# A change to a kernel

A Trainium2 kernel in raw Bass. Each change is traced through the code before it is run; then its result is given, and at the end why.

## The inputs

From the reference program:

~~~python
kernel_name = 'mk_prb_d4_jaxref_r8_b8c64a'
~~~

The reference program's inputs, by name, type and shape:

~~~text
L0_attn_x: float32 [16, 256, 128]
L0_attn_norm_weight: float32 [128]
L0_attn_Wk: float32 [64, 128]
L0_attn_Wv: float32 [128, 128]
L0_attn_Wq: float32 [64, 128]
L0_attn_eta: float32 [64]
L0_attn_Wout: float32 [128, 128]
L0_ffn_W1: float32 [512, 128]
L0_ffn_b1: float32 [512]
L0_ffn_W2: float32 [128, 512]
L0_ffn_b2: float32 [128]
L1_attn_norm_g: float32 [128]
L1_attn_norm_b: float32 [128]
L1_attn_qw: float32 [128, 128]
L1_attn_kw: float32 [128, 128]
L1_attn_vw: float32 [128, 128]
L1_attn_ow: float32 [128, 128]
L1_attn_ob: float32 [128]
L1_attn_ffn_norm_g: float32 [128]
L1_attn_ffn_norm_b: float32 [128]
L1_attn_w1: float32 [256, 128]
L1_attn_b1: float32 [256]
L1_attn_w2: float32 [128, 256]
L1_attn_b2: float32 [128]
L1_ffn_gate_w: float32 [128, 4]
L1_ffn_gate_b: float32 [4]
L1_ffn_dp_w1: float32 [128, 64]
L1_ffn_dp_b1: float32 [64]
L1_ffn_dp_w2: float32 [64, 1]
L1_ffn_dp_b2: float32 [1]
L1_ffn_ew1: float32 [4, 128, 256]
L1_ffn_eb1: float32 [4, 256]
L1_ffn_ew2: float32 [4, 256, 128]
L1_ffn_eb2: float32 [4, 128]
L2_attn_mem_W: float32 [128, 128]
L2_attn_mem_b: float32 [128]
L2_attn_P: float32 [10, 128]
L2_attn_Wi: float32 [128, 128]
L2_attn_bi: float32 [128]
L2_attn_Wl1: float32 [128, 128]
L2_attn_bl1: float32 [128]
L2_attn_Wl2: float32 [128, 128]
L2_attn_bl2: float32 [128]
L2_attn_Wo: float32 [128, 128]
L2_attn_bo: float32 [128]
L2_attn_fgate: float32 [1]
L2_attn_lrate: float32 [1]
L2_attn_Wg: float32 [128, 256]
L2_attn_bg: float32 [128]
L2_attn_W1: float32 [512, 128]
L2_attn_b1: float32 [512]
L2_attn_W2: float32 [128, 512]
L2_attn_b2: float32 [128]
L2_attn_g1: float32 [128]
L2_attn_be1: float32 [128]
L2_attn_g2: float32 [128]
L2_attn_be2: float32 [128]
L2_attn_g3: float32 [128]
L2_attn_be3: float32 [128]
L2_ffn_gate: float32 [128, 8]
L2_ffn_W1: float32 [8, 128, 512]
L2_ffn_b1: float32 [8, 512]
L2_ffn_W2: float32 [8, 512, 128]
L2_ffn_b2: float32 [8, 128]
L2_ffn_Ws1: float32 [128, 512]
L2_ffn_bs1: float32 [512]
L2_ffn_Ws2: float32 [512, 128]
L2_ffn_bs2: float32 [128]
L3_attn_w_qkv: float32 [384, 128]
L3_attn_b_qkv: float32 [384]
L3_attn_w_out: float32 [128, 128]
L3_attn_b_out: float32 [128]
L3_ffn_w1: float32 [8, 128, 512]
L3_ffn_b1: float32 [8, 512]
L3_ffn_w2: float32 [8, 512, 128]
L3_ffn_b2: float32 [8, 128]
L3_ffn_gate_w: float32 [128, 8]
L3_ffn_gate_b: float32 [8]
~~~

## The kernel

This version passes the check below. Parts that the changes do not touch are left out, as marked.

~~~python
from contextlib import ExitStack
import numpy as np
import concourse.bass as bass
from concourse import mybir
ALU = mybir.AluOpType
ACT = mybir.ActivationFunctionType
F32 = mybir.dt.float32
I32 = mybir.dt.int32
BF16 = mybir.dt.bfloat16
AX = mybir.AxisListType.X
T = 4096
NB, S = 16, 256
TW = 512
NT = T // TW
C = 8
NC = S // C
EARLY = [
    ("wk", 128), ("wq", 128), ("wv", 128), ("wout", 128), ("f1", 512), ("f2", 512),
    ("q1", 128), ("k1", 128), ("v1", 128), ("o1", 128), ("w11", 256), ("w12", 256),
    ("gw1", 4), ("dw1", 64), ("dw2", 1),
]
WEIGHTS = [
# ... lines 23 to 26 left out
BIASES = [
# ... lines 28 to 35 left out
CONSTS = [
# ... lines 37 to 41 left out
ECONSTS = [("sel", 1024), ("dq", 256), ("dk", 256)]
def offsets(table):
    at, n = {}, 0
    for name, w in table:
        at[name] = (n, w)
        n += w
    return at, n
WAT, NW = offsets(WEIGHTS)
EAT, NE = offsets(EARLY + ECONSTS)
BAT, NBI = offsets(BIASES)
CAT, NCO = offsets(CONSTS)
def constants():
# ... lines 54 to 82 left out
    c["desc"] = np.tile(8.0 - np.arange(8), (128, 1))
    c["par"] = (p[:, None] // 64 == (p[None, :] // C) % 2)
    c["i40"] = np.tile(np.arange(40)[None, :], (128, 1))
    c["pcol"] = p[:, None]
    c["colr"] = np.tile(np.concatenate([(p // 8) % 4 == r for r in range(4)])[None, :], (128, 1))
    c["colr"] = np.tile(c["colr"], 1)
    return {n: np.asarray(a, np.float32) for n, a in c.items()}
class Eng:
    def __init__(self, sem):
        self.sem, self.n, self.items = sem, 0, []
    def __call__(self, fn, *waits):
        self.items.append((fn, flat(waits), True))
        self.n += 1
        return (self.sem, self.n)
    def chain(self, fn, *waits):
        return self(fn, (self.sem, self.n), *waits)
    def last(self):
        return (self.sem, self.n)
    def dma(self, fn, tok, *waits):
        self.items.append((lambda e: fn(e).then_inc(tok[0], 16), flat(waits), False))
    def play(self, eng):
        seen = {}
        for fn, waits, counted in self.items:
            for sem, v in waits:
                if v > seen.get(id(sem), 0):
                    eng.wait_ge(sem, v)
                    seen[id(sem)] = v
            r = fn(eng)
            if counted:
                r.then_inc(self.sem, 1)
def flat(waits):
    out = []
    for w in waits:
        if isinstance(w, list):
            out += flat(w)
        elif w is not None:
            out.append(w)
    return out
class Ring:
    def __init__(self, ids):
        self.idle = [(k, []) for k in ids]
        self.n = len(self.idle)
    def get(self):
        return self.idle.pop(0)
    def free(self, k, *toks):
        self.idle.append((k, list(toks)))
    def reset(self):
        assert len(self.idle) == self.n
        self.idle = [(k, []) for k, _ in sorted(self.idle)]
def pipe(gens, depth):
    gens = iter(gens)
    live = []
    while True:
        if len(live) < depth:
            g = next(gens, None)
            if g is not None:
                live.append(g)
        if not live:
            return
        for g in list(live):
            if next(g, 1) is not None:
                live.remove(g)
def program(nc, xT, early, wts, bia, con, m1, m2, m3, outT):
    with ExitStack() as ctx:
        def sb(name, shape, dt=F32):
            return ctx.enter_context(nc.sbuf_tensor(name, shape, dt))
        def sem(name):
            return ctx.enter_context(nc.semaphore(name))
        A, V, G, P, SP = (Eng(sem("s_" + n)) for n in ("act", "dve", "pool", "pe", "sp"))
        BIG = [sb(f"big{i}", [128, T]) for i in range(8)]
        WT = sb("wt", [128, NW])
        BI = sb("bi", [128, NBI])
        CO = sb("co", [128, NCO])
        MW = sb("mw", [128, 8192])
        TMP = sb("tmp", [128, 9, TW])
        SM = sb("sm", [128, 1100])
        PS = ctx.enter_context(nc.psum_tensor("ps", [128, 8, 512], F32))
        def W(n, a=0, b=None):
            if n in EAT:
                o, w = EAT[n]
                return MW[:, 2048 + o + a:2048 + o + (w if b is None else b)]
            o, w = WAT[n]
            return WT[:, o + a:o + (w if b is None else b)]
        def B(n, a=0, b=None):
            o, w = BAT[n]
            return BI[:, o + a:o + (w if b is None else b)]
        def K(n, a=0, b=None):
            if n in EAT:
                return W(n, a, b)
            o, w = CAT[n]
            return CO[:, o + a:o + (w if b is None else b)]
        smat = [0]
        def small(n):
            a = smat[0]
            smat[0] += n
            assert smat[0] <= 1100
            return SM[:, a:a + n]
        PB = Ring(range(8))
        TB = Ring(range(9))
        RST = small(32)
        RR = Ring(range(8))
        def mm(out, lhsT, rhs, start=True, stop=True):
            return lambda e: e.matmul(out, lhsT, rhs, start=start, stop=stop)
        def mms(*fs):
            def go(e):
                for f in fs:
                    r = f(e)
                return r
            return go
        def act(out, in_, f, scale=1.0, bias=None, **kw):
            if f == ACT.Copy:
                return lambda e: e.activation(out, in_, f, scale=scale, **kw)
            return lambda e: e.activation(out, in_, f, bias=K("zero")[0:out.shape[0], :] if bias is None else bias,
                                          scale=scale, **kw)
        def tt(out, a, b, op):
            return lambda e: e.tensor_tensor(out, a, b, op)
        def ts(out, a, s1, s2, op0, op1=None):
            if op1 is None:
                return lambda e: e.tensor_scalar(out, a, s1, None, op0)
            return lambda e: e.tensor_scalar(out, a, s1, s2, op0, op1)
        def stt(out, a, s, b, op0, op1):
            return lambda e: e.scalar_tensor_tensor(out=out, in0=a, scalar=s, in1=b, op0=op0, op1=op1)
        def ttr(out, a, b, acc):
            return lambda e: e.tensor_tensor_reduce(out, a, b, 1.0, 0.0, ALU.mult, ALU.add, acc)
        def red(out, a, op=ALU.add):
            return lambda e: e.tensor_reduce(out, a, AX, op)
        def rcp(out, a):
            return lambda e: e.reciprocal(out, a)
        def tr(out, a):
            n = a.shape[0]
            return lambda e: e.transpose(out, a, K("ident")[0:n, 0:n])
        def cp(out, a):
            return lambda e: e.tensor_copy(out, a)
        MU, AD, SU, MX, MN = ALU.mult, ALU.add, ALU.subtract, ALU.max, ALU.min
        def bar():
            toks = [e.last() for e in (A, V, G, P)]
            for e in (A, V, G, P):
                e.items.append((lambda eng: None, toks, False))
            for r in (PB, TB, RR):
                r.reset()
            return toks
        def sl(t):
            return slice(t * TW, (t + 1) * TW)
        s_x, s_w, s_c, s_m1, s_m2, s_m3 = (sem(n) for n in ("d_x", "d_w", "d_c", "d_m1", "d_m2", "d_m3"))
        X = BIG[1]
# ... lines 228 to 235 left out
        def rstd_gen(sq, k, eps, mean, res, floor=None, n=TW):
# ... lines 237 to 254 left out
            res.append((b, p))
        def ln_gen(src, dst, t, eps=None, gb=None, rms=False, wait=()):
            s = sl(t)
            if not rms:
                b, w = PB.get()
                p = P(mm(PS[:, b, :], K("mean"), src[:, s]), w, *wait)
                yield
                v = V(tt(dst[:, s], src[:, s], PS[:, b, :], SU), p)
# ... lines 263 to 279 left out
            if gb is not None and len(gb) == 2:
                yield
                A(act(dst[:, s], dst[:, s], ACT.Identity, bias=gb[1]), v)
        def lin_gen(t, dst, w, src, f, bias=None, scale=1.0):
            b, wt = PB.get()
            p = P(mm(PS[:, b, :], w, src[:, sl(t)]), wt)
            yield
            a = A(act(dst[:, sl(t)], PS[:, b, :], f, bias=bias, scale=scale), p)
            PB.free(b, a)
        def ffn_gen(t, src, w1, b1, nh, func, w2, fin):
            bo, wo = PB.get()
            hs = []
# ... lines 292 to 310 left out
        pipe((ln_gen(X, XN, t) for t in range(NT)), 4)
        bar()
        pipe((ln_gen(XN, XR, t, eps=K("eps6"), gb=[B("nw")], rms=True) for t in range(NT)), 4)
# ... lines 314 to 332 left out
        pipe([g for t in range(NT) for g in (phi_gen(t, KB, W("wk"), EK), phi_gen(t, Q, W("wq")),
                                              lin_gen(t, VT, W("wv"), XR, ACT.Copy))], 4)
        qs = small(8)
# ... lines 336 to 346 left out
        RND = 12582912.0
# ... lines 348 to 354 left out
        def fin0(t):
            def f(b, p):
                V(stt(X[:, sl(t)], PS[:, b, :], B("f2b"), X[:, sl(t)], AD, AD), p)
                return V.chain(tt(X[:, sl(t)], X[:, sl(t)], XN[:, sl(t)], AD))
            return f
        pipe((ffn_gen(t, XN, lambda j: W("f1", 128 * j, 128 * j + 128), lambda j: B("f1b", j, j + 1), 4, ACT.Relu,
                      lambda j: W("f2", 128 * j, 128 * j + 128), fin0(t)) for t in range(NT)), 2)
        bar()
        def cv(buf, c, r=slice(0, 128)):
            return buf[r, 128 * c:128 * c + 128]
        U = BIG[7]
        Mst = U[:, 0:1024].rearrange("p (a d) -> p a d", a=8)
        Mun = U[:, 1024:2048].rearrange("p (a d) -> p a d", a=8)
        EKBL = U[:, 2048:3072].rearrange("p (a h f) -> p a h f", a=8, h=2)
        RT = [U[:, 3072:3776].rearrange("p (j x) -> p j x", j=8), TMP[:, 0:2, :].rearrange("p a n -> p (a n)")[:, 0:704]
              .rearrange("p (j x) -> p j x", j=8)]
        EXP = TMP[:, 2:4, :].rearrange("p a n -> p (a n)")[:, 0:704].rearrange("p (j x) -> p j x", j=8)
# ... lines 372 to 377 left out
        SC = [TMP[:, 6 + i, :] for i in range(2)]
# ... lines 379 to 381 left out
        KEM = [XN[:, 256 * i:256 * i + 256].rearrange("p (k n) -> p k n", k=2) for i in range(2)]
        def sv(i):
            o = SC[i]
            return dict(ek=o[:, 0:64], kap=o[:, 64:65], eb=o[:, 65:66], vs=o[:, 66:67], c=o[:, 67:68],
                        G=o[:, 68:92], e1=o[:, 92:172], rep=o[:, 172:252], B=o[:, 252:260], F=o[:, 260:268],
                        x=o[:, 268:356], t8=o[:, 356:364], kapn=o[:, 364:365], nB=o[:, 365:373],
                        K3=o[:, 373:400], C2=o[:, 400:424], d8=o[:, 424:432], u8=o[:, 432:440])
        st = small(64)
# ... lines 390 to 412 left out
        def outer(a, n, b, m):
            return (a.rearrange("p (x y) -> p x y", y=1).broadcast_to((128, n, m)),
                    b.rearrange("p (x y) -> p x y", x=1).broadcast_to((128, n, m)))
# ... lines 416 to 518 left out
        for _ in prep(0):
# ... lines 520 to 522 left out
        P_, q_ = Pst, qst
# ... lines 524 to 662 left out
        pipe((mo_gen(b_) for b_ in range(NB)), 4)
        bar()
        X = BIG[0]
        XG, XA, QF, KF, YF = BIG[2], BIG[3], BIG[4], BIG[5], BIG[6]
        XN = BIG[1]
        pipe((ln_gen(X, XN, t) for t in range(NT)), 4)
# ... lines 669 to 673 left out
        gsc = small(32)
        def group_norm(src, dst, g_, b_):
            for n in range(NB):
                V.chain(lambda e, n=n: e.bn_stats(bst, src[:, n * S:(n + 1) * S]))
# ... lines 678 to 715 left out
        pipe([g for t in range(NT) for g in (qk_gen(t, W("q1"), QF, "dq"), qk_gen(t, W("k1"), KF, "dk"))], 3)
        bar()
        AB = BIG[7]
        KM = [AB[:, 1024 * i:1024 * i + 1024].rearrange("p (r n) -> p r n", r=4) for i in range(2)]
        VM = [AB[:, 2048 + 1024 * i:3072 + 1024 * i].rearrange("p (a r n) -> p a r n", a=2, r=4) for i in range(2)]
        KT_ = [BIG[6][:, 256 * i:256 * i + 256].rearrange("p (a n) -> p a n", a=2) for i in range(2)]
        VTK = [BIG[6][:, 512 + 256 * i:768 + 256 * i].rearrange("p (a n) -> p a n", a=2) for i in range(2)]
        SBD = [BIG[6][:, 1024 + 128 * i:1152 + 128 * i] for i in range(2)]
        YT = [BIG[6][:, 1280 + 256 * i:1536 + 256 * i] for i in range(2)]
        S1 = [BIG[6][:, 1792 + 1024 * i:2816 + 1024 * i].rearrange("p (a r n) -> p a r n", a=2, r=4) for i in range(2)]
        setfree = [[], []]
# ... lines 727 to 789 left out
        pipe((ret_gen(n) for n in range(NB)), 2)
        bar()
        group_norm(XA, XG, B("fg1"), B("fb1"))
        def fin1(t):
            def f(b, p):
                v = V(stt(X[:, sl(t)], PS[:, b, :], B("b12"), X[:, sl(t)], AD, AD), p)
                return V.chain(tt(X[:, sl(t)], X[:, sl(t)], XA[:, sl(t)], AD))
            return f
# ... lines 798 to 800 left out
        R = [BIG[7][:, 256 * i:256 * i + 256] for i in range(8)]
        def r3(ap, n):
            return ap[:, 0:32 * n].rearrange("p (b e) -> p b e", e=n)
        def bc(ap, n):
            return ap.rearrange("p (b e) -> p b e", e=1).broadcast_to((128, 32, n))
        def logits(wt, n, bias, dst):
            p = P(mms(*[mm(PS[:, 0, n * k:n * k + n], XN[:, 128 * k:128 * k + 128], wt) for k in range(32)]))
            if bias is None:
                V.chain(cp(dst[:, 0:32 * n], PS[:, 0, 0:32 * n]), p)
            else:
                V.chain(tt(r3(dst, n), r3(PS[:, 0, :], n),
                           bias.rearrange("p (b e) -> p b e", b=1).broadcast_to((128, 32, n)), AD), p)
        def softmax8(lg, n, tmp):
            m, z = small(32), small(32)
            V.chain(red(m, r3(lg, n), MX))
            V.chain(tt(r3(lg, n), r3(lg, n), bc(m, n), SU))
            a = A(act(lg[:, 0:32 * n], lg[:, 0:32 * n], ACT.Exp), V.last())
            V.chain(red(z, r3(lg, n)), a)
            V.chain(rcp(z, z))
            V.chain(tt(r3(lg, n), r3(lg, n), bc(z, n), MU))
        def moe(n, nh, w1, b1, func, w2, b2, wtok, waits):
            def gen(t, e_):
                b, w = PB.get()
# ... lines 824 to 829 left out
                PB.free(b, a0)
                def fin(bo, p):
                    v = V(stt(TMP[:, kb, :], PS[:, bo, :], b2(e_), TMP[:, kb, :], AD, MU), p, a0)
                    v2 = V.chain(tt(X[:, sl(t)], X[:, sl(t)], TMP[:, kb, :], AD))
                    TB.free(kb, v2)
                    return v
# ... lines 836 to 890 left out
        pipe((ln_gen(X, XN, t) for t in range(NT)), 4)
# ... lines 892 to 894 left out
        def xt_gen(k, dst):
            b, w = PB.get()
            p = P(mms(*[tr(PS[:, b, 128 * j:128 * j + 128], XN[:, 128 * (k + j):128 * (k + j) + 128])
                        for j in range(4)]), w)
            yield
            a = A(act(dst[:, 128 * k:128 * k + 512], PS[:, b, :], ACT.Copy), p)
            PB.free(b, a)
        pipe((xt_gen(4 * k, XT) for k in range(8)), 2)
        bar()
        d_idx = nc.dram_tensor("d_idx", (4096,), mybir.dt.uint32).ap()
        d_xt = nc.dram_tensor("d_xt", (4096, 136), F32).ap()
        d_acc = nc.dram_tensor("d_acc", (4096, 128), F32).ap()
        d_xs = nc.dram_tensor("d_xs", (5120, 128), F32).ap()
        d_ys = nc.dram_tensor("d_ys", (5120, 128), F32).ap()
# ... lines 909 to 913 left out
        IX = small(32).bitcast(mybir.dt.uint32)
        def views(a, n, b, m):
            return (a[:, 0:n].rearrange("p (x y) -> p x y", y=1).broadcast_to((128, n, m)),
                    b.rearrange("p (x y) -> p x y", x=1).broadcast_to((128, n, m)))
# ... lines 918 to 922 left out
        V.chain(lambda e: e.memset(thr, 0.0))
        def b32(ap):
            return ap.rearrange("p (b e) -> p b e", b=1).broadcast_to((128, 32, 8))
        for bit in range(29, -1, -1):
# ... lines 927 to 934 left out
        def prefix(m, out, tmp):
            p = P(mms(mm(PS[:, 0, 0:256], K("lt"), m), mm(PS[:, 0, 256:512], K("one"), m)), V.last())
            V.chain(cp(tmp, PS[:, 0, 256:512]), p)
            x, y = tmp, out
            for sh in (1, 2, 4, 8, 16):
                V.chain(cp(y[:, 0:8 * sh], x[:, 0:8 * sh]))
                V.chain(tt(y[:, 8 * sh:256], x[:, 8 * sh:256], x[:, 0:256 - 8 * sh], AD))
                x, y = y, x
            V.chain(tt(x, x, PS[:, 0, 256:512], SU))
            V.chain(tt(out, x, PS[:, 0, 0:256], AD))
# ... lines 945 to 961 left out
        OH = BIG[4][:, :].bitcast(BF16).rearrange("p (x n) -> p x n", n=32)
        OL = BIG[5][:, :].bitcast(BF16).rearrange("p (x v n) -> p x v n", v=2, n=16)
        V.chain(tt(OH, *views(ph, 256, K("i40", 0, 32), 32), ALU.is_equal))
        LO = BIG[6][:, 0:2048].bitcast(BF16).rearrange("p (x n) -> p x n", n=16)
# ... lines 966 to 975 left out
        IDX = BIG[6][:, 2048:2048 + 32].bitcast(mybir.dt.uint32).rearrange("p (h l) -> p h l", h=2)
# ... lines 977 to 1006 left out
        def gx(e_):
            return BIG[3][:, 544 * e_:544 * e_ + 544] if e_ < 7 else BIG[7][:, 0:544]
        def experts2():
            YO = [BIG[5][:, 512 * i:512 * i + 512] for i in range(8)]
            def gen(e_):
# ... lines 1012 to 1035 left out
                kk, aa = hs[3]
                p = P(mm(PS[:, bo, :], MW[:, 4096 + 512 * e_ + 384:4096 + 512 * e_ + 512], TMP[:, kk, :],
                         start=False, stop=True), aa)
                TB.free(kk, p)
                yield
                k, w = TB.get()
                a = A(act(TMP[:, k, :], PS[:, bo, :], ACT.Identity, bias=B("m2b2", e_, e_ + 1)), p, w)
                yield
                p = P(mms(*[tr(PS[:, bo, 128 * q:128 * q + 128], TMP[:, k, 128 * q:128 * q + 128]) for q in range(4)]), a)
                TB.free(k, p)
                yield
                for q in range(4):
                    v = V(ts(YO[e_][:, 128 * q:128 * q + 128], PS[:, bo, 128 * q:128 * q + 128],
                             gx(e_)[:, 136 * q + 128 + e_:136 * q + 129 + e_], None, MU), p)
                PB.free(bo, v)
                before = (s_s[e_ - 1], 64) if e_ else (s_z, 64)
                for q in range(4):
                    c = 4 * e_ + q
                    src = YO[e_][:, 128 * q:128 * q + 128]
                    G.dma(lambda e, src=src, c=c: e.indirect_dma_start(
                        d_acc, bass.IndirectOffsetOnAxis(ap=IX[:, c:c + 1], axis=0), src, None, compute_op=AD),
                        (s_s[e_], 0), v, before)
            pipe((gen(e_) for e_ in range(8)), 2)
            s_a = sem("d_a")
            SP.dma(lambda e: e.dma_start(BIG[6][:, :].rearrange("p (b d) -> p b d", b=32),
                                         d_acc.rearrange("(b p) d -> p b d", p=128)), (s_a, 16), (s_s[7], 64), bar())
            for k in range(8):
                b, w = PB.get()
                p = P(mms(*[tr(PS[:, b, 128 * q:128 * q + 128], BIG[6][:, 512 * k + 128 * q:512 * k + 128 * q + 128])
                            for q in range(4)]), w, (s_a, 16))
                v = V(tt(X[:, 512 * k:512 * k + 512], X[:, 512 * k:512 * k + 512], PS[:, b, :], AD), p)
                PB.free(b, v)
        XP = DG[0:32, 0:2048].rearrange("p (b d) -> p b d", b=16)
        for q_ in range(4):
            b, w = PB.get()
            p = P(mms(*[tr(PS[0:32, b, 128 * j:128 * j + 128],
                           XN[:, 256 * (4 * q_ + j) + 96:256 * (4 * q_ + j) + 128]) for j in range(4)]), w)
            a = A(act(XP[:, 4 * q_:4 * q_ + 4, :], PS[0:32, b, :].rearrange("p (b d) -> p b d", b=4), ACT.Copy), p)
            PB.free(b, a)
        bar()
        wm, wz = small(32), small(32)
        SCL = 128 ** -0.5
        def win_gen(k):
            half = k % 2
            nk = 160 if half else 128
            q0 = 128 * k
            b, w = PB.get()
            p = P(mm(PS[:, b, 0:nk], XN[:, q0:q0 + 128], XN[:, q0 + 128 - nk:q0 + 128]), w)
            yield
            kt, w = TB.get()
            sc_ = TMP[:, kt, 0:nk]
            v = V(stt(sc_, PS[:, b, 0:nk], SCL, K("band") if half else K("band0"), MU, AD), p, w)
            PB.free(b, v)
            v = V.chain(red(wm[:, k:k + 1], sc_, MX))
            v = V.chain(ts(wm[:, k:k + 1], wm[:, k:k + 1], -1.0, None, MU))
            yield
            a = A(act(sc_, sc_, ACT.Exp, bias=wm[:, k:k + 1], accum_out=wz[:, k:k + 1]), v)
            yield
            v = V(rcp(wz[:, k:k + 1], wz[:, k:k + 1]), a)
            v = V.chain(ts(sc_, sc_, wz[:, k:k + 1], None, MU))
            yield
            b, w = PB.get()
            fs = [tr(PS[:, b, 0:128], sc_[:, nk - 128:nk])]
            if half:
                fs.append(tr(PS[0:32, b, 128:256], sc_[:, 0:32]))
            p = P(mms(*fs), v, w)
            yield
            a = A(act(TMP[:, kt, 256:384], PS[:, b, 0:128], ACT.Copy), p)
            if half:
                a = A(act(TMP[0:32, kt, 384:512], PS[0:32, b, 128:256], ACT.Copy), p)
            yield
            fs = [mm(PS[:, b, 256:384], XT3[:, k, :], TMP[:, kt, 256:384], stop=not half)]
            if half:
                fs.append(mm(PS[:, b, 256:384], XP[:, k // 2, :], TMP[0:32, kt, 384:512], start=False))
            p = P(mms(*fs), a)
            TB.free(kt, p)
            yield
            v = V(tt(X1[:, q0:q0 + 128], PS[:, b, 256:384], XN[:, q0:q0 + 128], AD), p)
            PB.free(b, v)
        pipe((win_gen(k) for k in range(32)), 4)
        bar()
        pipe((ln_gen(X1, X1, t, gb=[B("g21"), B("be21")]) for t in range(NT)), 4)
        bar()
        def kn_gen(src, dst, n0, n):
            k, w = TB.get()
            a = A(act(TMP[:, k, 0:n], src[:, n0:n0 + n], ACT.Square), w)
            yield
            res = []
            yield from rstd_gen(a, k, None, False, res, 1e-12, n)
            b, p = res[0]
            v = V(tt(dst[:, n0:n0 + n], src[:, n0:n0 + n], PS[:, b, 0:n], MU), p)
            PB.free(b, v)
        pk = small(50)
# ... lines 1129 to 1131 left out
        bim = small(1)
        V(tt(bim, B("memb"), B("bi"), SU))
        bar()
        DF = DG
        def mem_gen(kn, kp, h1, h2, df, n0, n):
            s = slice(n0, n0 + n)
            b, w = PB.get()
            p = P(mm(PS[:, b, 0:n], W("wi"), kn[:, s]), w)
            yield
            k, w = TB.get()
            a = A(act(TMP[:, k, 0:n], PS[:, b, 0:n], ACT.Identity, bias=B("bi")), p, w)
            PB.free(b, a)
            yield
            b, w = PB.get()
            p = P(mm(PS[:, b, 0:n], W("wl1"), TMP[:, k, 0:n]), a, w)
            yield
            k2, w = TB.get()
            a = A(act(TMP[:, k2, 0:n], PS[:, b, 0:n], ACT.Silu, bias=B("bl1")), p, w)
            PB.free(b, a)
            yield
            b, w = PB.get()
            p = P(mm(PS[:, b, 0:n], W("wl2"), TMP[:, k2, 0:n]), a, w)
            TB.free(k2, p)
            yield
            a = A(act(h2[:, s], PS[:, b, 0:n], ACT.Silu, bias=B("bl2")), p)
            PB.free(b, a)
            yield
            b, w = PB.get()
            p = P(mm(PS[:, b, 0:n], W("memT"), h2[:, s]), a, w)
            yield
            v = V(stt(df[:, s], PS[:, b, 0:n], B("memb"), TMP[:, k, 0:n], AD, SU), p)
            PB.free(b, v)
            TB.free(k, v)
# ... lines 1165 to 1169 left out
        PB = Ring(range(7))
        def gr_gen(k, n, h2, df):
            s = slice(128 * k, 128 * k + n)
            b, w = PB.get()
            p = P(mms(tr(PS[0:n, b, 0:128], h2[:, s]),
                      tr(PS[0:n, b, 128:256], df[:, s])), w)
            yield
            kt, w = TB.get()
            a = A(act(TMP[0:n, kt, 0:256], PS[0:n, b, 0:256], ACT.Copy), p, w)
            PB.free(b, a)
            yield
            last = n != 128
            p = P(mm(PS[:, 7, 0:128], TMP[0:n, kt, 0:128], TMP[0:n, kt, 128:256], start=(k == 0 and not last), stop=last), a)
            TB.free(kt, p)
        pipe([gr_gen(k, 128, H2, DF) for k in range(32)] + [gr_gen(0, 10, ph2, pdf)], 3)
        wnew = TMP[:, 8, 0:128]
# ... lines 1186 to 1192 left out
        PB = Ring(range(8))
        TB = Ring(range(8))
        MO = KN
        def mo2_gen(t):
# ... lines 1197 to 1200 left out
            k, w = TB.get()
            a = A(act(TMP[:, k, :], PS[:, b, :], ACT.Identity, bias=B("memb")), p, w)
            PB.free(b, a)
            yield
            b, w = PB.get()
            p = P(mm(PS[:, b, :], W("wo2"), TMP[:, k, :]), a, w)
            yield
            a = A(act(MO[:, s], PS[:, b, :], ACT.Identity, bias=B("bo2")), p)
            PB.free(b, a)
            yield
# ... lines 1211 to 1213 left out
            yield
            a = A(act(TMP[:, k, :], PS[:, b, :], ACT.Sigmoid, bias=B("bg")), p)
            PB.free(b, a)
            yield
            v = V(tt(DG[:, s], X1[:, s], MO[:, s], SU), a)
            v = V.chain(tt(DG[:, s], DG[:, s], TMP[:, k, :], MU))
            TB.free(k, v)
# ... lines 1221 to 1223 left out
        pipe((mo2_gen(t) for t in range(NT)), 3)
        bar()
        TB = Ring(range(9))
        X2 = DG
        pipe((ln_gen(DG, X2, t, gb=[B("g22"), B("be22")]) for t in range(NT)), 4)
        bar()
        def fin2(t):
            def f(b, p):
                return V(stt(H1[:, sl(t)], PS[:, b, :], B("b22"), X2[:, sl(t)], AD, AD), p)
            return f
# ... lines 1234 to 1236 left out
        pipe((ln_gen(H1, H1, t, gb=[B("g23"), B("be23")]) for t in range(NT)), 4)
        bar()
        fetch2()
        def fin2s(t):
            def f(b, p):
                v = V(stt(X[:, sl(t)], PS[:, b, :], B("bs2"), X[:, sl(t)], AD, AD), p)
                return V.chain(tt(X[:, sl(t)], X[:, sl(t)], H1[:, sl(t)], AD))
            return f
# ... lines 1245 to 1248 left out
        mw_free = bar()
        SP.dma(lambda e: e.dma_start(MW[:, :], m3), (s_m3, 16), mw_free, (s_m2, 16))
        pipe((ln_gen(X, XN, t) for t in range(NT)), 4)
        bar()
        XU = BIG[5]
# ... lines 1254 to 1259 left out
        p3 = r3(R[0], 8)
        V.chain(red(m, p3, MX))
        V.chain(tt(p3, p3, bc(m, 8), ALU.is_equal))
        V.chain(tt(p3, p3, K("desc").rearrange("p (b e) -> p b e", b=1).broadcast_to((128, 32, 8)), MU))
        V.chain(red(m, p3, MX))
        V.chain(tt(p3, p3, bc(m, 8), ALU.is_equal))
        SCR = BIG[7][:, 3072:4096]
# ... lines 1267 to 1269 left out
        EXI, IXP = SCR[:, 600:640].bitcast(I32), IX
        V.chain(red(cnt, R[0].rearrange("p (b e) -> p e b", e=8)))
        p = P(mm(PS[:, 1, 0:8], K("one"), cnt), V.last())
        V.chain(ts(e1, PS[:, 1, 0:8], 127.0, None, AD), p)
        V.chain(cp(nt.bitcast(I32), e1))
        V.chain(ts(e1.bitcast(I32), nt.bitcast(I32), 7, None, ALU.arith_shift_right))
        V.chain(cp(nt, e1.bitcast(I32)))
        V.chain(cp(e1, nt))
        x, y = e1, e2
        for sh in (1, 2, 4):
            V.chain(cp(y[:, 0:sh], x[:, 0:sh]))
            V.chain(tt(y[:, sh:8], x[:, sh:8], x[:, 0:8 - sh], AD))
            x, y = y, x
        pre, tot = R[1], R[2]
        prefix(R[0], pre, tot)
        V.chain(tt(y, x, nt, SU))
        V.chain(ts(y, y, 128.0, None, MU))
        V.chain(tt(r3(pre, 8), r3(pre, 8), b32(y), AD))
        V.chain(tt(pre, pre, R[0], MU))
        V.chain(red(m, r3(pre, 8)))
        vix = V.chain(cp(IXP, m))
        for k in range(32):
            G.dma(lambda e, k=k: e.indirect_dma_start(
                d_xs, bass.IndirectOffsetOnAxis(ap=IXP[:, k:k + 1], axis=0), XU3[:, k, :], None),
                (s_sx, 0), vix, A.last(), (s_zx, 80))
        V.chain(tt(oh, *views(K("i40"), 40, x, 8), ALU.is_ge))
        V.chain(red(expf, oh))
        V.chain(ts(expf, expf, 7.0, None, MN))
        V.chain(cp(EXI, expf))
        V.chain(tt(oh, *views(expf, 40, K("i40", 0, 8), 8), ALU.is_equal))
        V.chain(ts(ohT, expf, K("pcol"), None, ALU.is_equal))
        pr4 = TMP[:, 0:3, :].rearrange("p a n -> p (a n)")[:, 0:1280].rearrange("p (i j e) -> p i j e", j=4, e=8)
        V.chain(tt(pr4, oh.rearrange("p i (j e) -> p i j e", j=1).broadcast_to((128, 40, 4, 8)),
                   B("m3b1").rearrange("p (i e j) -> p i j e", i=1, e=8).broadcast_to((128, 40, 4, 8)), MU))
        V.chain(red(b1t, pr4))
        bar()
        XSA, XSB = BIG[6], BIG[7][:, 2048:3072]
        xs3 = d_xs.rearrange("(i p) d -> p i d", p=128)
        ys3 = d_ys.rearrange("(i p) d -> p i d", p=128)
        def tile(i):
            return XSA[:, 128 * i:128 * i + 128] if i < 32 else XSB[:, 128 * (i - 32):128 * (i - 31)]
        for g_ in range(5):
            sbv = (XSA[:, 1024 * g_:1024 * g_ + 1024] if g_ < 4 else XSB).rearrange("p (i d) -> p i d", i=8)
            SP.dma(lambda e, g_=g_, sbv=sbv: e.dma_start(sbv, xs3[:, 8 * g_:8 * g_ + 8, :]), (s_lx[g_], 16), (s_sx, 512))
        QF, KF, VF, CF = BIG[2], BIG[3], BIG[4], BIG[5]
        pipe([g for t in range(NT) for g in (lin_gen(t, QF, W("qkv", 0, 128), XN, ACT.Identity, bias=B("bqkv", 0, 1)),
                                              lin_gen(t, KF, W("qkv", 128, 256), XN, ACT.Identity, bias=B("bqkv", 1, 2)))], 4)
        VF3 = VF[:, :].rearrange("p (b d) -> p b d", b=32)
        def v3_gen(k):
            b, w = PB.get()
            p = P(mms(*[mm(PS[:, b, 128 * j:128 * j + 128], XN[:, 128 * (k + j):128 * (k + j) + 128], W("qkv", 256, 384))
                        for j in range(4)]), w)
            yield
            v = V(tt(VF3[:, k:k + 4, :], PS[:, b, :].rearrange("p (b d) -> p b d", b=4),
                     B("bv3").rearrange("p (b d) -> p b d", b=1).broadcast_to((128, 4, 128)), AD), p)
            PB.free(b, v)
        pipe((v3_gen(4 * k) for k in range(8)), 2)
        bar()
        def e3_gen(i):
            b, w = PB.get()
            p = P(tr(PS[:, b, 0:128], tile(i)), w, (s_lx[i // 8], 16), (s_m3, 16))
            yield
            k, w = TB.get()
            a = A(act(TMP[:, k, 0:128], PS[:, b, 0:128], ACT.Copy), p, w)
            yield
            def first(e, k=k, b=b):
                x = e.value_load(EXI[0:1, i:i + 1], min_val=0, max_val=7)
                return e.matmul(PS[:, b, :], TMP[:, k, 0:128], MW[:, bass.ds(x * 512, 512)], start=True, stop=True)
            p = P(first, a)
            TB.free(k, p)
            yield
            k, w = TB.get()
            v = V(cp(TMP[:, k, :], PS[:, b, :]), p, w)
            yield
            p = P(mms(*[tr(PS[:, b, 128 * j:128 * j + 128], TMP[:, k, 128 * j:128 * j + 128]) for j in range(4)]), v)
            yield
            for j in range(4):
                if j % 4 == 3:
                    v = V(ts(TMP[:, k, 384:512], PS[:, b, 384:512], b1t[:, i, 3:4], 0.0, AD, MX), p, a)
                else:
                    a = A(act(TMP[:, k, 128 * j:128 * j + 128], PS[:, b, 128 * j:128 * j + 128], ACT.Relu,
                              bias=b1t[:, i, j:j + 1]), p)
            PB.free(b, a, v)
            yield
            b, w = PB.get()
            def second(e, k=k, b=b):
                x = e.value_load(EXI[0:1, i:i + 1], min_val=0, max_val=7)
                e.matmul(PS[:, b, 0:128], ohT[:, i:i + 1].broadcast_to((128, 128)), W("b2r"), start=True, stop=False)
                for j in range(4):
                    r = e.matmul(PS[:, b, 0:128], TMP[:, k, 128 * j:128 * j + 128],
                                 MW[:, bass.ds(x * 512 + (4096 + 128 * j), 128)], start=False, stop=(j == 3))
                return r
            p = P(second, a, v, w)
            TB.free(k, p)
            yield
            v = V(cp(tile(i), PS[:, b, 0:128]), p)
            PB.free(b, v)
            if i % 8 == 7:
                g_ = i // 8
                sbv = (XSA[:, 1024 * g_:1024 * g_ + 1024] if g_ < 4 else XSB).rearrange("p (i d) -> p i d", i=8)
                SP.dma(lambda e: e.dma_start(ys3[:, 8 * g_:8 * g_ + 8, :], sbv), (s_wy, 16 * g_ + 16), v)
        pipe((e3_gen(i) for i in range(40)), 4)
        for e_ in (A, V, G, P):
            e_.items.append((lambda eng: None, [(s_wy, 80)], False))
        bar()
        YG = BIG[1][:, :].rearrange("p (b d) -> p b d", b=32)
        def y3_gather(k):
            G.dma(lambda e: e.indirect_dma_start(
                YG[:, k, :], None, d_ys, bass.IndirectOffsetOnAxis(ap=IXP[:, k:k + 1], axis=0)), (s_gy, 0), (s_wy, 80))
        EN = CF
        esum = small(8)
        def en_gen(t):
            k, w = TB.get()
            a = A(act(TMP[:, k, :], QF[:, sl(t)], ACT.Square), w)
            yield
            b, w = PB.get()
            p = P(mm(PS[:, b, :], K("s8"), TMP[:, k, :]), a, w)
            TB.free(k, p)
            yield
            a = A(act(EN[:, sl(t)], PS[:, b, :], ACT.Sqrt, accum_out=esum[:, t:t + 1]), p)
            PB.free(b, a)
        pipe((en_gen(t) for t in range(NT)), 3)
        bar()
        et = small(2)
        V(red(et[:, 0:1], esum))
        p = P(mm(PS[:, 0, 0:1], K("one"), et[:, 0:1]), V.last())
        V(ts(et[:, 1:2], PS[:, 0, 0:1], 0.1 / (128.0 * T), None, MU), p)
        V.chain(ts(EN[:, :], EN[:, :], et[:, 1:2], None, ALU.is_gt))
        V.chain(tt(KF[:, :], KF[:, :], EN[:, :], MU))
        bar()
        ISQ = float(np.float32(1.0) / np.sqrt(np.float32(8.0)))
        QM = [BIG[6][:, 1024 * i:1024 * i + 1024].rearrange("p (r n) -> p r n", r=4) for i in range(2)]
        VM = [BIG[6][:, 2048 + 1024 * i:3072 + 1024 * i].rearrange("p (a r n) -> p a r n", a=2, r=4) for i in range(2)]
        PP = [BIG[7][:, 512 * i:512 * i + 512].rearrange("p (a n) -> p a n", a=2) for i in range(8)]
        PTT = [BIG[5][:, 512 * i:512 * i + 512].rearrange("p (a n) -> p a n", a=2) for i in range(8)]
        prg = Ring(range(8))
        ptr = Ring(range(8))
        mxr = Ring(range(8))
        mx = small(16)
        ZZ = [small(32) for _ in range(2)]
        setfree = [[], []]
        con_ = {}
        def at_gen(n, h_):
            i = n % 2
            c0 = n * S
            g_, r = h_ // 4, h_ % 4
            r32 = slice(32 * g_, 32 * g_ + 32)
            if h_ == 0:
                w0 = setfree[i]
                vq = [V(ts(QM[i][:, q, :], QF[:, c0:c0 + S], K("rm", q, q + 1), None, MU), w0) for q in range(4)]
                gv = [G(tt(VM[i][:, h], VF3[:, 2 * n + h, :].rearrange("p (r n) -> p r n", r=1).broadcast_to((128, 4, 128)),
                           K("colr").rearrange("p (r n) -> p r n", r=4), MU), w0) for h in range(2)]
                y3_gather(2 * n)
                y3_gather(2 * n + 1)
                con_[n] = (vq, gv, w0) + PB.get()
            vq, gv, w0, bo, wo = con_[n]
            b, w = PB.get()
            p = P(mms(*[mm(PS[:, b, 256 * h:256 * h + 256], QM[i][r32, r, 128 * h:128 * h + 128],
                           KF[r32, c0:c0 + S]) for h in range(2)]), vq, w)
            yield
            m_, wm_ = mxr.get()
            mm_ = mx[:, 2 * m_:2 * m_ + 2]
            v = V(red(mm_, PS[:, b, :].rearrange("p (h n) -> p h n", h=2), MX), p, wm_)
            v = V.chain(ts(mm_, mm_, -ISQ, None, MU))
            yield
            kp, wp = prg.get()
            for h in range(2):
                a = A(act(PP[kp][:, h, :], PS[:, b, 256 * h:256 * h + 256], ACT.Exp, scale=ISQ,
                          bias=mm_[:, h:h + 1], accum_out=ZZ[i][:, 16 * h + h_:16 * h + h_ + 1]), v, wp, w0)
            mxr.free(m_, a)
            PB.free(b, a)
            yield
            b, w = PB.get()
            p = P(mms(*[tr(PS[:, b, 256 * jh + 128 * ih:256 * jh + 128 * ih + 128],
                           PP[kp][:, ih, 128 * jh:128 * jh + 128]) for jh in range(2) for ih in range(2)]), a, w)
            prg.free(kp, p)
            yield
            kt, wt = ptr.get()
            f = PTT[kt]
            if r % 2:
                a2 = A(act(f, PS[:, b, :].rearrange("p (a n) -> p a n", a=2), ACT.Copy), p, wt)
            else:
                a2 = V(cp(f, PS[:, b, :].rearrange("p (a n) -> p a n", a=2)), p, wt)
            PB.free(b, a2)
            yield
            py = P(mms(*[mm(PS[r32, bo, 0:256], VM[i][:, jh, r, r32], PTT[kt][:, jh, :],
                            start=(r == 0 and jh == 0), stop=(r == 3 and jh == 1)) for jh in range(2)]), a2, gv, wo)
            ptr.free(kt, py)
            if h_ < 15:
                return
            yield
            k2, w2 = TB.get()
            v = V(rcp(ZZ[i], ZZ[i]), a)
            v = V.chain(cp(TMP[:, k2, 0:256].rearrange("p (a d) -> p a d", d=8),
                           ZZ[i].rearrange("p (a d) -> p a d", d=1).broadcast_to((128, 32, 8))), w2)
            k, w = TB.get()
            a = A(act(TMP[:, k, 0:256], PS[:, bo, 0:256], ACT.Copy), py, w)
            p = P(mms(*[mm(PS[:, bo, 128 * h:128 * h + 128], TMP[:, k2, 128 * h:128 * h + 128], K("ident"))
                        for h in range(2)]), v, a)
            TB.free(k2, p)
            yield
            v = V(tt(TMP[:, k, 0:256], TMP[:, k, 0:256], PS[:, bo, 0:256], MU), p)
            yield
            p = P(mm(PS[:, bo, 0:256], W("w3o"), TMP[:, k, 0:256]), v)
            TB.free(k, p)
            yield
            v = V(stt(X[:, c0:c0 + S], PS[:, bo, 0:256], B("bo3"), X[:, c0:c0 + S], AD, AD), p)
            PB.free(bo, v)
            setfree[i] = [v, py, p]
        pipe((at_gen(n, h_) for n in range(NB) for h_ in range(16)), 6)
        bar()
        for k in range(8):
            b, w = PB.get()
            p = P(mms(*[tr(PS[:, b, 128 * q:128 * q + 128], YG[:, 4 * k + q, :]) for q in range(4)]), w, (s_gy, 512))
            v = V(tt(X[:, 512 * k:512 * k + 512], X[:, 512 * k:512 * k + 512], PS[:, b, :], AD), p)
            PB.free(b, v)
        done = bar()
        s_o = sem("d_o")
        SP.dma(lambda e: e.dma_start(outT, X[:, :]), (s_o, 16), done)
        SP.items.append((lambda eng: None, [(s_o, 16)], False))
        block = ctx.enter_context(nc.Block())
        @block.sync
        def _(e):
            SP.play(e)
        @block.scalar
        def _(e):
            A.play(e)
        @block.vector
        def _(e):
            V.play(e)
        @block.gpsimd
        def _(e):
            G.play(e)
        @block.tensor
        def _(e):
            P.play(e)
def kernel(**inp):
    import concourse.bacc as bacc
    from concourse.bass_utils import run_bass_kernel_spmd as run
    f = {k: np.asarray(v) for k, v in inp.items()}
    def pad(a):
        out = np.zeros((128, a.shape[1]), np.float32)
        out[:a.shape[0]] = a
        return out
    def blocks(a):
        n = a.shape[0] // 128
        return a.reshape(n, 128, a.shape[1]).transpose(1, 0, 2).reshape(128, -1)
    def col(a):
        return a.reshape(-1, 128).T
    def row(a):
        return np.broadcast_to(a.reshape(1, -1), (128, a.size))
    L0, L1, L2, L3 = "L0_attn_", "L1_attn_", "L2_attn_", "L3_attn_"
    w = dict(
        wk=np.concatenate([f[L0 + "Wk"].T] * 2, 1), wq=np.concatenate([f[L0 + "Wq"].T] * 2, 1), wv=f[L0 + "Wv"].T,
        wout=f[L0 + "Wout"].T, f1=f["L0_ffn_W1"].T, f2=blocks(f["L0_ffn_W2"].T),
        q1=f[L1 + "qw"].T, k1=f[L1 + "kw"].T, v1=f[L1 + "vw"].T, o1=f[L1 + "ow"].T, w11=f[L1 + "w1"].T,
        w12=blocks(f[L1 + "w2"].T), gw1=f["L1_ffn_gate_w"], dw1=f["L1_ffn_dp_w1"], dw2=pad(f["L1_ffn_dp_w2"]),
        wi=f[L2 + "Wi"].T, wl1=f[L2 + "Wl1"].T, wl2=f[L2 + "Wl2"].T, memT=f[L2 + "mem_W"].T, wo2=f[L2 + "Wo"].T,
        wg=blocks(f[L2 + "Wg"].T), w21=f[L2 + "W1"].T, w22=blocks(f[L2 + "W2"].T), gw2=f["L2_ffn_gate"],
        ws1=f["L2_ffn_Ws1"], ws2=blocks(f["L2_ffn_Ws2"]), pT=f[L2 + "P"].T,
        qkv=f[L3 + "w_qkv"].T, w3o=f[L3 + "w_out"].T, gw3=f["L3_ffn_gate_w"],
        b2r=pad(f["L3_ffn_b2"]))
    b = dict(
# ... lines 1533 to 1538 left out
        memb=col(f[L2 + "mem_b"]), bi=col(f[L2 + "bi"]), bl1=col(f[L2 + "bl1"]), bl2=col(f[L2 + "bl2"]),
        bo2=col(f[L2 + "bo"]), fgate=row(f[L2 + "fgate"]), lrate=row(f[L2 + "lrate"]), bg=col(f[L2 + "bg"]),
        b21=col(f[L2 + "b1"]), b22=col(f[L2 + "b2"]), g21=col(f[L2 + "g1"]), be21=col(f[L2 + "be1"]),
        g22=col(f[L2 + "g2"]), be22=col(f[L2 + "be2"]), g23=col(f[L2 + "g3"]), be23=col(f[L2 + "be3"]),
# ... lines 1543 to 1545 left out
        gb3=row(f["L3_ffn_gate_b"]), bv3=row(f[L3 + "b_qkv"][256:384]))
    def moe(w1, w2):
        e = w1.shape[0]
        return np.concatenate([w1.transpose(1, 0, 2).reshape(128, -1),
                               w2.reshape(e, -1, 128, 128).transpose(2, 0, 1, 3).reshape(128, -1)], 1)
    c = constants()
    arrays = {
        "xT": f["L0_attn_x"].reshape(NB, NC, C, 128).transpose(3, 1, 0, 2).reshape(128, T),
        "early": np.concatenate([w[n] for n, _ in EARLY] + [c[n] for n, _ in ECONSTS], 1),
        "wts": np.concatenate([w[n] for n, _ in WEIGHTS], 1),
# ... lines 1556 to 1563 left out
    args = [nc.dram_tensor(k, v.shape, F32, kind="ExternalInput").ap() for k, v in arrays.items()]
    args.append(nc.dram_tensor("outT", (128, T), F32, kind="ExternalOutput").ap())
    program(nc, *args)
    r = run(nc, [arrays], core_ids=[0])
    return np.ascontiguousarray(r.results[0]["outT"].T).reshape(NB, S, 128)
~~~

## The check

Each version is built for the chip and then run in the instruction-level simulator with its race detector on. The run must end, and the outputs must be finite and agree with the reference within bounds. A version can fail by a data race, a semaphore race, a deadlock, NaN or inf, wrong values, a read of memory that it has not written, or a refusal by the build. The simulator fills memory that was never written with NaN and refuses most reads of bytes that still belong to an earlier tile.

## Change 1, to the kernel above

~~~diff
--- before.py
+++ after.py
@@ -1398,85 +1398,144 @@
         V.chain(tt(KF[:, :], KF[:, :], EN[:, :], MU))
         bar()
         ISQ = float(np.float32(1.0) / np.sqrt(np.float32(8.0)))
-        QM = [BIG[6][:, 1024 * i:1024 * i + 1024].rearrange("p (r n) -> p r n", r=4) for i in range(2)]
-        VM = [BIG[6][:, 2048 + 1024 * i:3072 + 1024 * i].rearrange("p (a r n) -> p a r n", a=2, r=4) for i in range(2)]
-        PP = [BIG[7][:, 512 * i:512 * i + 512].rearrange("p (a n) -> p a n", a=2) for i in range(8)]
-        PTT = [BIG[5][:, 512 * i:512 * i + 512].rearrange("p (a n) -> p a n", a=2) for i in range(8)]
-        prg = Ring(range(8))
+        def half(buf, i):
+            return buf[:, 2048 * i:2048 * i + 2048].bitcast(BF16).rearrange("p (h n) -> p h n", h=16)
+        sets = [(half(MW, 0), half(MW, 1)), (half(MW, 2), half(MW, 3)), (half(BIG[5], 0), half(BIG[5], 1))]
+        PTT = [BIG[6][:, 512 * i:512 * i + 512].rearrange("p (a n) -> p a n", a=2) for i in range(8)]
+        AT = BIG[7]
+        PQ = [[AT[:, 768 * i + 384 * j:768 * i + 384 * j + 384].bitcast(BF16).rearrange("p (a n) -> p a n", a=3)
+               for j in range(2)] for i in range(2)]
+        V9 = [AT[:, 1536 + 288 * i:1824 + 288 * i].rearrange("p (a h d) -> p a h d", a=2, d=9) for i in range(2)]
+        RES = AT[:, 2112:2368]
+        M3 = [AT[:, 2368 + 128 * i:2496 + 128 * i].bitcast(BF16) for i in range(2)]
+        MXB = [AT[:, 2624 + 48 * i:2672 + 48 * i].bitcast(BF16).rearrange("p (a k h) -> p a k h", a=2, h=16)
+               for i in range(2)]
+        MX_ = [AT[:, 2720 + 32 * i:2752 + 32 * i].rearrange("p (a h) -> p a h", a=2) for i in range(2)]
+        MXR = AT[:, 2784:2816].rearrange("p (a h) -> p a h", a=2)
+        IDB = AT[:, 2816:2880].bitcast(BF16)
+        ZR = [AT[:, 2880 + 32 * i:2912 + 32 * i].rearrange("p (a h) -> p a h", a=2) for i in range(2)]
+        d_pt = nc.dram_tensor("d_pt", (NB, 2, 3, 128, 256), BF16).ap()
+        d_mr = nc.dram_tensor("d_mr", (NB, 48, 256), BF16).ap()
+        s_pw, s_st, s_mw, s_mr = ([sem(f"d_{n_}{i}") for i in range(2)] for n_ in ("pw", "st", "mw", "mr"))
+        V(cp(IDB, K("ident")))
+        for q_, k_ in sets:
+            V(lambda e, k_=k_: e.memset(k_[32:64], 1.0))
+        for i in range(2):
+            V(lambda e, i=i: e.memset(V9[i], 1.0))
+        bar()
         ptr = Ring(range(8))
-        mxr = Ring(range(8))
-        mx = small(16)
-        ZZ = [small(32) for _ in range(2)]
-        setfree = [[], []]
-        con_ = {}
+        v9free, setdone, maxtok, scored, bld = [[], []], {}, {}, {}, {}
+        QROW = (0, 0, 0, 1, 1, 2)
+        KROW = (0, 1, 2, 0, 1, 0)
+        def build(n):
+            i, st_ = n % 2, sets[n % 3]
+            c0 = n * S
+            k_ = n // 2
+            for j, src in ((0, QF), (1, KF)):
+                x_ = src[:, c0:c0 + S]
+                pq = PQ[i][j]
+                G.chain(cp(pq[:, 0, :], x_), *([(s_pw[i], 32 * k_)] if k_ else []))
+                G.chain(tt(RES, x_, pq[:, 0, :], SU))
+                G.chain(cp(pq[:, 1, :], RES))
+                G.chain(tt(RES, RES, pq[:, 1, :], SU))
+                g = G.chain(cp(pq[:, 2, :], RES))
+                SP.dma(lambda e, j=j, pq=pq: e.dma_start(d_pt[n, j].rearrange("a p n -> p a n"), pq), (s_pw[i], 0), g)
+            for j, rows in ((0, QROW), (1, KROW)):
+                for t, part in enumerate(rows):
+                    SP.dma(lambda e, j=j, t=t, part=part: e.dma_start(
+                        st_[j][8 * t:8 * t + 8], d_pt[n, j, part].rearrange("(h d) n -> d h n", d=8)),
+                        (s_st[i], 0), (s_pw[i], 32 * k_ + 32), setdone.get(n - 3), scored.get(n - 2))
+            bld[n] = (s_st[i], 192 * k_ + 192)
+        def max_gen(n, h_):
+            i = n % 2
+            qs, ks = sets[n % 3]
+            b, w = PB.get()
+            p = P(mms(*[mm(PS[:, b, 256 * a_:256 * a_ + 256], qs[0:48, h_, 128 * a_:128 * a_ + 128], ks[0:48, h_, :])
+                        for a_ in range(2)]), bld[n], w)
+            if h_ == 15:
+                scored[n] = p
+            yield
+            v = V(red(MX_[i][:, :, h_], PS[:, b, :].rearrange("p (h n) -> p h n", h=2), MX), p)
+            PB.free(b, v)
+            if h_ < 15:
+                return
+            yield
+            V.chain(ts(MX_[i], MX_[i], -1.0, None, MU))
+            V.chain(cp(MXB[i][:, :, 0, :], MX_[i]), maxtok.get(n - 2))
+            V.chain(tt(MXR, MX_[i], MXB[i][:, :, 0, :], SU))
+            V.chain(cp(MXB[i][:, :, 1, :], MXR))
+            V.chain(tt(MXR, MXR, MXB[i][:, :, 1, :], SU))
+            v = V.chain(cp(MXB[i][:, :, 2, :], MXR))
+            b, w = PB.get()
+            p = P(mms(*[mm(PS[0:48, b, 128 * a_:128 * a_ + 128], MXB[i][:, a_].rearrange("p k h -> p (k h)"), IDB)
+                        for a_ in range(2)]), v, w)
+            yield
+            k_ = n // 2
+            v = V(cp(M3[i][0:48, :], PS[0:48, b, 0:256]), p, *([(s_mw[i], 16 * k_)] if k_ else []))
+            PB.free(b, v)
+            maxtok[n] = p
+            SP.dma(lambda e: e.dma_start(d_mr[n], M3[i][0:48, :]), (s_mw[i], 0), v)
+            SP.dma(lambda e: e.dma_start(qs[48:51].rearrange("p h n -> p (h n)"),
+                                         d_mr[n].rearrange("(k h) n -> k (h n)", k=3)),
+                   (s_mr[i], 0), (s_mw[i], 16 * k_ + 16), setdone.get(n - 2))
         def at_gen(n, h_):
             i = n % 2
             c0 = n * S
-            g_, r = h_ // 4, h_ % 4
-            r32 = slice(32 * g_, 32 * g_ + 32)
+            qs, ks = sets[n % 3]
             if h_ == 0:
-                w0 = setfree[i]
-                vq = [V(ts(QM[i][:, q, :], QF[:, c0:c0 + S], K("rm", q, q + 1), None, MU), w0) for q in range(4)]
-                gv = [G(tt(VM[i][:, h], VF3[:, 2 * n + h, :].rearrange("p (r n) -> p r n", r=1).broadcast_to((128, 4, 128)),
-                           K("colr").rearrange("p (r n) -> p r n", r=4), MU), w0) for h in range(2)]
+                if n + 2 < NB:
+                    build(n + 2)
                 y3_gather(2 * n)
                 y3_gather(2 * n + 1)
-                con_[n] = (vq, gv, w0) + PB.get()
-            vq, gv, w0, bo, wo = con_[n]
-            b, w = PB.get()
-            p = P(mms(*[mm(PS[:, b, 256 * h:256 * h + 256], QM[i][r32, r, 128 * h:128 * h + 128],
-                           KF[r32, c0:c0 + S]) for h in range(2)]), vq, w)
-            yield
-            m_, wm_ = mxr.get()
-            mm_ = mx[:, 2 * m_:2 * m_ + 2]
-            v = V(red(mm_, PS[:, b, :].rearrange("p (h n) -> p h n", h=2), MX), p, wm_)
-            v = V.chain(ts(mm_, mm_, -ISQ, None, MU))
-            yield
-            kp, wp = prg.get()
-            for h in range(2):
-                a = A(act(PP[kp][:, h, :], PS[:, b, 256 * h:256 * h + 256], ACT.Exp, scale=ISQ,
-                          bias=mm_[:, h:h + 1], accum_out=ZZ[i][:, 16 * h + h_:16 * h + h_ + 1]), v, wp, w0)
-            mxr.free(m_, a)
+                g = G(cp(V9[i][:, :, :, 0:8], VF3[:, 2 * n:2 * n + 2, :].rearrange("p a (h d) -> p a h d", d=8)), v9free[i])
+                con_[n] = (g,) + PB.get()
+            g, bo, wo = con_[n]
+            b, w = PB.get()
+            p = P(mms(*[mm(PS[:, b, 256 * jh:256 * jh + 256], ks[0:51, h_, 128 * jh:128 * jh + 128], qs[0:51, h_, :])
+                        for jh in range(2)]), (s_mr[i], 16 * (n // 2) + 16), w)
+            yield
+            kt, wt = ptr.get()
+            a = A(act(PTT[kt], PS[:, b, :].rearrange("p (a n) -> p a n", a=2), ACT.Exp, scale=ISQ), p, wt)
             PB.free(b, a)
             yield
-            b, w = PB.get()
-            p = P(mms(*[tr(PS[:, b, 256 * jh + 128 * ih:256 * jh + 128 * ih + 128],
-                           PP[kp][:, ih, 128 * jh:128 * jh + 128]) for jh in range(2) for ih in range(2)]), a, w)
-            prg.free(kp, p)
-            yield
-            kt, wt = ptr.get()
-            f = PTT[kt]
-            if r % 2:
-                a2 = A(act(f, PS[:, b, :].rearrange("p (a n) -> p a n", a=2), ACT.Copy), p, wt)
-            else:
-                a2 = V(cp(f, PS[:, b, :].rearrange("p (a n) -> p a n", a=2)), p, wt)
-            PB.free(b, a2)
-            yield
-            py = P(mms(*[mm(PS[r32, bo, 0:256], VM[i][:, jh, r, r32], PTT[kt][:, jh, :],
-                            start=(r == 0 and jh == 0), stop=(r == 3 and jh == 1)) for jh in range(2)]), a2, gv, wo)
+            py = P(mms(*[mm(PS[:, bo, 144 * ih + 9 * h_:144 * ih + 9 * h_ + 9], PTT[kt][:, jh, 128 * ih:128 * ih + 128],
+                            V9[i][:, jh, h_, :], start=(jh == 0), stop=(jh == 1)) for ih in range(2) for jh in range(2)]),
+                   a, g, wo)
             ptr.free(kt, py)
             if h_ < 15:
                 return
-            yield
-            k2, w2 = TB.get()
-            v = V(rcp(ZZ[i], ZZ[i]), a)
-            v = V.chain(cp(TMP[:, k2, 0:256].rearrange("p (a d) -> p a d", d=8),
-                           ZZ[i].rearrange("p (a d) -> p a d", d=1).broadcast_to((128, 32, 8))), w2)
+            v9free[i] = [py]
+            setdone[n] = py
+            yield
+            c9 = PS[:, bo, 0:288].rearrange("p (a h d) -> p a h d", a=2, d=9)
+            v = V(rcp(ZR[i], c9[:, :, :, 8]), py)
             k, w = TB.get()
-            a = A(act(TMP[:, k, 0:256], PS[:, bo, 0:256], ACT.Copy), py, w)
-            p = P(mms(*[mm(PS[:, bo, 128 * h:128 * h + 128], TMP[:, k2, 128 * h:128 * h + 128], K("ident"))
-                        for h in range(2)]), v, a)
-            TB.free(k2, p)
-            yield
-            v = V(tt(TMP[:, k, 0:256], TMP[:, k, 0:256], PS[:, bo, 0:256], MU), p)
-            yield
-            p = P(mm(PS[:, bo, 0:256], W("w3o"), TMP[:, k, 0:256]), v)
+            c8 = TMP[:, k, 0:256].rearrange("p (a h d) -> p a h d", a=2, d=8)
+            v = V.chain(tt(c8, c9[:, :, :, 0:8],
+                           ZR[i].rearrange("p a (h d) -> p a h d", d=1).broadcast_to((128, 2, 16, 8)), MU), w)
+            yield
+            p = P(mms(*[tr(PS[:, bo, 128 * a_:128 * a_ + 128], TMP[:, k, 128 * a_:128 * a_ + 128]) for a_ in range(2)]), v)
+            yield
+            a = A(act(TMP[:, k, 256:512], PS[:, bo, 0:256], ACT.Copy), p)
+            yield
+            p = P(mm(PS[:, bo, 0:256], W("w3o"), TMP[:, k, 256:512]), a)
             TB.free(k, p)
             yield
             v = V(stt(X[:, c0:c0 + S], PS[:, bo, 0:256], B("bo3"), X[:, c0:c0 + S], AD, AD), p)
             PB.free(bo, v)
-            setfree[i] = [v, py, p]
-        pipe((at_gen(n, h_) for n in range(NB) for h_ in range(16)), 6)
+        con_ = {}
+        build(0)
+        build(1)
+        def order():
+            for h_ in range(16):
+                yield max_gen(0, h_)
+            for n in range(NB):
+                for h_ in range(16):
+                    yield at_gen(n, h_)
+                    if n + 1 < NB and h_ < 8:
+                        yield max_gen(n + 1, 2 * h_)
+                        yield max_gen(n + 1, 2 * h_ + 1)
+        pipe(order(), 6)
         bar()
         for k in range(8):
             b, w = PB.get()
~~~

### Trace

1. The diff by hunk.
 - `QM`, `VM`, `PP`, `prg`, `mxr`, `ZZ` and `setfree` go. `sets` brings three bf16 (query, key) pairs: MW columns 0:4096, MW 4096:8192, and BIG[5]. `PTT` moves to BIG[6]; `AT` is BIG[7] columns 0:2944.
 - New DRAM `d_pt` and `d_mr`, and eight semaphores `s_pw`, `s_st`, `s_mw`, `s_mr`, two of each.
 - V sets up `IDB`, `k_[32:64]` and `V9`, then `bar()`.
 - `build(n)`: G splits QF and KF into three bf16 parts, and SP sends them through `d_pt` into `sets[n % 3]`.
 - `max_gen`: scores, row maxima, and their three-way split through `d_mr` into `qs[48:51]`.
 - `at_gen`: transposed scores with K=51, Exp, a product with `V9` into bank `bo`, normalising, projection.
 - `order()` interleaves; `pipe(order(), 6)`.

2. Sizes in AT. PQ is 2·768 = 1536 columns; V9 is 2·288, ending at 2112; RES ends at 2368; M3 at 2624; MXB at 2720 (48 fp32 = 96 bf16 = 2·3·16); MX_ at 2784; MXR at 2816; IDB at 2880; ZR at 2944. None overlaps. `half` gives 4096 bf16 = 16·256. All fit.

3. Are the reused buffers dead? MW was last read by `second` in `e3_gen`, BIG[5] as EN by `tt(KF..., EN...)`, and both precede a `bar()`. BIG[6] and the XSB part of BIG[7] were read by the `ys3` DMAs, and all four engines wait `(s_wy, 80)`. SP is not in `bar()`, but its first set writes wait `s_pw`, whose DMAs wait `g`, a G token after the bar. So the first trip is ordered after the memsets.

4. Is every operand byte written? Query rows 0:48 come from six 8-row DMAs and rows 48:51 from `d_mr`. Key rows 32:48 are overwritten by t=4,5, and rows 48:51 keep 1.0. Matmuls read 0:48 or 0:51. `V9[..., 8]` keeps 1.0, since the copy writes only 0:8. Covered.

5. Legality. G touches only SBUF; every PSUM write by V or A that might be narrow is absent, as M3 and MXB are SBUF outputs. Score products have 256 columns, within one bank. The DMA views are [8,16,256] on both sides, [128,3,256] on both sides, and 3 by 4096 for the maxima. Row 16k+h of `d_mr` matches `"p k h -> p (k h)"`.

6. Accumulation in `bo`. Each (ih, h) pair runs jh=0 with start and jh=1 with stop back to back. A later start clears bits across the bank, as the Trainium skill's PSUM page says, but earlier pairs are then complete and their data stays. 2·144 = 288 columns fit.

7. Semaphore counts. A build adds 2·16 to `s_pw[i]` and 12·16 = 192 to `s_st[i]`; waits are `32 * k_ + 32` and `192 * k_ + 192`. Could build n+2 add to `s_st[i]` before `max_gen(n)` has waited? Its DMAs carry `scored.get(n)`, and `max_gen(n,15)` first ran before `at_gen(n,0)` calls `build(n + 2)`: eight `at_gen` starts earlier for n≥1, one round earlier for n=0. So that token exists. G's reuse of PQ waits `32 * k_`. `s_mw` and `s_mr` advance 16 per image and are waited for in full.

8. Reuse of a set. `build(n)` overwrites the set that image n-3 read, and is meant to wait `setdone.get(n - 3)`. It is called as `build(n + 2)` inside `at_gen(n,0)`, so the key is n-1. Is `setdone[n - 1]` in the dictionary yet? It is stored after `py` in the third segment of `at_gen(n-1,15)`: segment 1 emits scores, 2 Exp, 3 `py` and then `setdone[n] = py`.

9. Running `pipe` by hand for n=1. Let `at_gen(0,15)` start in round R-1. At the start of round R, the live list holds `at_gen(0,14)` and `at_gen(0,15)`: `at_gen(0,13)` returned in R-1, and `max_gen(1,15)`, started eight rounds before R-1, has four segments. Two is below 6, so `at_gen(1,0)` is added. Round R runs head 14 segment 3, head 15 segment 2, then `at_gen(1,0)` segment 1, which calls `build(3)`. `setdone[0]` is stored only in R+1. So `setdone.get(0)` is None, and `flat` drops it (`elif w is not None`). The recorded items never gain the wait later.

10. Does another wait order `build(3)`'s writes into `sets[0]` after image 0's reads? Its remaining waits are `(s_pw[1], 64)` and `scored[1]`.
 - `scored[1]` is the PE token of `max_gen(1,15)`, emitted before `at_gen(0,8)`. It says nothing of heads 8 to 15.
 - `s_pw[1]` reaches 64 after G's split for image 3. Those G instructions wait on their own chain and `(s_pw[1], 32)`; the G item before them in image 0 is the `V9` copy, with empty `v9free`. They read only QF, KF, `PQ` and `RES`. No PE token of image 0's late heads is there.
 - SP's earlier items include the `d_mr` pair for image 1. Its V token follows the PE product with `IDB`, emitted two rounds after `max_gen(1,15)` began, about when `at_gen(0,9)` or `at_gen(0,10)` starts. Head 15's scores come later in PE order, so that token does not cover them.
 - SP's gate on `qs[48:51]` for image 1 uses `setdone.get(-1)`, which is None.

11. The unordered pair is therefore concrete: PE reads `ks[0:51, 15, ...]` and `qs[0:51, 15, :]` of `sets[0]` (MW 0:4096) for image 0, while SP's DMAs for image 3 write `st_[j][8 * t:8 * t + 8]` in the same bytes, all 16 heads at once. Neither happens before the other through any semaphore. Elapsed time may keep them apart on a particular run, since two DMA trips precede the write, but nothing guarantees it. A middle trip, n=7, has the same shape: `build(9)` asks for `setdone[6]` one round too soon. The last build, `build(15)` from `at_gen(13,0)`, misses `setdone[12]`.

12. Remaining places. The write to `qs[48:51]` comes in the tail of `max_gen(n,15)`, in the middle of `at_gen(n-1,...)`, so `setdone[n - 2]` is stored by then. `v9free[i]` at `at_gen(n,0)` is image n-2's, also stored. `maxtok.get(n - 2)` precedes the MXB rewrite. PB demand stays below 8: at most two `bo` banks plus a few short-lived ones. No wait points forward, so no deadlock shows. The contents of the omitted tables for `w3o` and `ident` are not printed and decide nothing here.

13. Weighing. Shapes, counts, coverage and legality close. The set-reuse guard is looked up one round before it is stored, so every schedule has an unordered DMA write against PE reads, beginning with `build(3)`. Wrong values could follow on unlucky timing, but the race detector should meet the unordered pair first. The forecast is a data race on the MW set.

Verdict before the run: it fails with a data race (chance of passing: 6 in 100).

### Result

The version deadlocked.

~~~text
DeadlockException: Deadlock detected!
simulate(): machine quiescent with 30 timeline(s) still parked — deadlock:
  core 0 I-15778: parked on SemWait { wait: SyncWait { sync_type: semaphore, id: 103, ant_name: Some("s_pe"), wait_mode: sem_ge_imm, wait_value: Some(2043), wait_reg: None }, receive_overhead_ns: 7 }
  core 0 I-158: parked on SemWait { wait: SyncWait { sync_type: semaphore, id: 101, ant_name: Some("s_dve"), wait_mode: sem_ge_imm, wait_value: Some(6061), wait_reg: None }, receive_overhead_ns: 0 }
  core 0 I-20038: parked on SemWait { wait: SyncWait { sync_type: semaphore, id: 103, ant_name: Some("s_pe"), wait_mode: sem_ge_imm, wait_value: Some(2092), wait_reg: None }, receive_overhead_ns: 35 }
[cut]
~~~

## Trying a fix

PE, in order, waits for its own later product. `at_gen(0,0)` starts one round after `max_gen(0,15)`, so its scores, waiting `(s_mr[0], 16)`, are queued before the `IDB` product of that generator's third segment. Calling the scores s_pe N, the product is N+1 and `py` of `at_gen(0,15)` N+50. The printed 2043 and 2092 differ by 49: likely V's `M3` copy and G's image-2 `V9` copy; 6061 fits SP awaiting that `M3` copy. The remaining parked lines are cut. The fault is `order()` joining image 0's maxima directly to its heads. A repair must queue the `IDB` product first; draining image 0's maxima in their own `pipe` does, as later images have eight heads between. Steps 8 to 11's lookup is mended too: `build(n + 2)` moves to head 1.

~~~diff
--- before.py
+++ after.py
@@ -1483,7 +1483,7 @@
             c0 = n * S
             qs, ks = sets[n % 3]
+            if h_ == 1 and n + 2 < NB:
+                build(n + 2)
             if h_ == 0:
-                if n + 2 < NB:
-                    build(n + 2)
                 y3_gather(2 * n)
                 y3_gather(2 * n + 1)
@@ -1527,7 +1527,6 @@
         build(0)
         build(1)
+        pipe((max_gen(0, h_) for h_ in range(16)), 6)
         def order():
-            for h_ in range(16):
-                yield max_gen(0, h_)
             for n in range(NB):
                 for h_ in range(16):
~~~

The separate `pipe` queues image 0's `IDB` product and both maxima DMAs before any head. Head 1 starts three rounds after head 0, while `setdone[n - 1]` is stored one round after it, so every build from `build(3)` gains its wait. That wait holds SP's in-order queue, but only for an earlier PE token; counts and space stay unchanged. The remaining risk is a race or numerical fault that the deadlock hid, since no head has run yet. Chance of passing: 80 in 100.

The patched version passed the check.

The run confirms that the machine no longer hangs; the patched version was not run on a chip. The patch cures the fault. It queues image 0's first heads only after the tail of its maxima, whose result those heads need in any case, and starts each later build one head later. By the same count, holding back `at_gen(0, 0)` inside `order()` until the `IDB` product is queued would also remove the deadlock, but that was not run. No run tested either hunk alone, so the move of `build(n + 2)` rests on recounting.

## Why change 1 failed

The deciding rule comes from the code: `play` issues each engine's items in list order, so a wait must not precede, in the same list, a step that its count needs. Here the wait on `s_mr[0]` needs the `IDB` product through V's `M3` copy and SP's two DMAs. Before the change each head took its own maxima within one generator, and its score products waited on `vq` and a free bank, not on a later PE product. A chip would hang too: the Trainium skill's page on hangs lists unsatisfiable semaphore waits as a cause.

The trace in hindsight. Step 12 went wrong: "No wait points forward, so no deadlock shows." It was asserted without running `pipe` for image 0. Step 7 had already noted "one round earlier for n=0", but used that gap only to show that `scored` was stored. It did not ask where the `IDB` product, two segments later, falls against the wait on `s_mr[0]`.

Steps 8 to 11 recount correctly: `setdone.get(n - 3)` is looked up one round before it is stored, so `build(3)` loses its guard. That fault lay behind the deadlock and no run showed it. The patched version does not have it, since `build(n + 2)` is called at head 1, after the token is stored. Step 13's ranking was false, since the deadlock comes at image 0, before `build(3)`.

To carry over. When generators are interleaved onto in-order engine queues, count the segments of the last producer against the start round of its first consumer, at the prologue as well as in the steady loop. A wait deadlocks if it is issued before a step on the same engine that its count cannot be reached without, whether directly or through other engines.
